# A change to a kernel

A Trainium2 kernel in Tile for eight cores. Each change is traced through the code before it is run; then its result is given, and at the end why.

## The inputs

From the reference program:

~~~python
kernel_name = 'mk_conv_preact_d2_conv_nhwc16_8150a6'
_drawn_inputs = setup_float32
def setup_float32(seed: int = 0):
    np.random.seed(seed)
    _w = jnp.asarray
    def _rec_inputs():
        import jax
        import jax.numpy as jnp
        _gk = jax.random.key(0)
        x = -7.109e-05 + 0.9999 * jax.random.normal(jax.random.fold_in(_gk, 1), (64, 256, 256, 16), jnp.float32)
        return x
    x = _rec_inputs()
    def _L0_conv_setup():
        import jax, jax.numpy as jnp
        import numpy as np
        from jax import lax
        N, H, W, C = (64, 256, 256, 16)
        O, K = (16, 3)
        key = jax.random.key(0)
        k_in, k_u, k_v, k_w = jax.random.split(key, 4)
        u = jax.random.normal(k_u, (O, K), dtype=jnp.float32) * np.sqrt(2.0 / (O + K)).astype(np.float32)
        v = jax.random.normal(k_v, (O, K), dtype=jnp.float32) * np.sqrt(2.0 / (O + K)).astype(np.float32)
        w = jax.random.normal(k_w, (O, C), dtype=jnp.float32) * np.sqrt(2.0 / (O + C)).astype(np.float32)
        b = jnp.zeros((O,), dtype=jnp.float32)
        inputs = jax.random.normal(k_in, (N, H, W, C), dtype=jnp.float32)
        return {'inputs': inputs, 'u': u, 'v': v, 'w': w, 'b': b}
    _L0_conv_all = _L0_conv_setup()
    _L0_conv_in = {k: v for k, v in _L0_conv_all.items() if k in ('u', 'v', 'w', 'b', )}
    del _L0_conv_all
    def _L1_conv_setup():
        import jax, jax.numpy as jnp
        import numpy as np
        from jax import lax
        N, H, W, C = (64, 256, 256, 16)
        O, K = (16, 3)
        key = jax.random.key(0)
        k_in, k_u, k_v, k_w = jax.random.split(key, 4)
        u = jax.random.normal(k_u, (O, K), dtype=jnp.float32) * np.sqrt(2.0 / (O + K)).astype(np.float32)
        v = jax.random.normal(k_v, (O, K), dtype=jnp.float32) * np.sqrt(2.0 / (O + K)).astype(np.float32)
        w = jax.random.normal(k_w, (O, C), dtype=jnp.float32) * np.sqrt(2.0 / (O + C)).astype(np.float32)
        b = jnp.zeros((O,), dtype=jnp.float32)
        inputs = jax.random.normal(k_in, (N, H, W, C), dtype=jnp.float32)
        return {'inputs': inputs, 'u': u, 'v': v, 'w': w, 'b': b}
    _L1_conv_all = _L1_conv_setup()
    _L1_conv_in = {k: v for k, v in _L1_conv_all.items() if k in ('u', 'v', 'w', 'b', )}
    del _L1_conv_all
    return {
        "x": x,
        "L0_conv_u": _L0_conv_in["u"],
        "L0_conv_v": _L0_conv_in["v"],
        "L0_conv_w": _L0_conv_in["w"],
        "L0_conv_b": _L0_conv_in["b"],
        "L1_conv_u": _L1_conv_in["u"],
        "L1_conv_v": _L1_conv_in["v"],
        "L1_conv_w": _L1_conv_in["w"],
        "L1_conv_b": _L1_conv_in["b"],
    }
def setup_float32(seed=0):
    import zlib
    import numpy as np
    out = dict(_drawn_inputs(seed))
    spreads = {'L0_conv_b': (0.0, 0.1), 'L1_conv_b': (0.0, 0.1)}
    factors = {}
    for name, (base, spread) in spreads.items():
        noise = np.random.default_rng([zlib.crc32(name.encode()), seed]).standard_normal(out[name].shape)
        drawn = base * np.exp(spread * noise) if base else spread * noise
        out[name] = jnp.asarray(drawn.astype(out[name].dtype))
    for name, factor in factors.items():
        out[name] = (out[name] * factor).astype(out[name].dtype)
    return out
def setup_inputs():
    return {k: jnp.asarray(v).astype(jnp.bfloat16) for k, v in setup_float32(0).items()}
~~~

## The kernel

This version passes the check below.

~~~python
import numpy as np
from concourse import mybir, bass
from concourse.libnrt import PhysicalAddress, get_dma_mask_from_physical, logical_to_physical_core_id
F32 = mybir.dt.float32
BF = mybir.dt.bfloat16
ALU = mybir.AluOpType
ACTF = mybir.ActivationFunctionType
POOL = mybir.EngineType.Pool
NIMG = 8
def input_shard_spec():
    return {"x": (("core_a", "core_b", "hbm"), None, None, None)}
def _tables():
    p = np.arange(128)
    r, wi, c = p // 64, (p // 16) % 4, p % 16
    mc = (c[:, None] == np.arange(16)[None]).astype(np.float32)
    wo = np.arange(6) - 1
    mu = np.zeros((128, 3, 6), np.float32)
    for j in range(3):
        mu[:, j, :] = (wi[:, None] - wo[None] + 1) == j
    mv = np.zeros((128, 3, 3), np.float32)
    for i in range(3):
        for ro in range(2):
            mv[:, i, ro] = (r - ro + 1) == i
        mv[:, i, 2] = np.where(r == 0, i == 2, i == 0)
    mg = np.zeros((128, 2, 32), np.float32)
    for g in range(8):
        mg[:, :, g * 4 : g * 4 + 4] = ((c // 2) == g)[:, None, None]
    ident = np.eye(128, dtype=np.float32)
    return np.concatenate([a.reshape(128, -1) for a in (mc, mu, mv, mg, ident)], axis=1)
def kernel(tc, ins, outs):
    nc = tc.nc
    x, out = ins["x"], outs[0]
    xv = x[:].rearrange("n (p r) w c -> n p r (w c)", r=2)
    ov = out[:].rearrange("n (p r) w c -> n p r (w c)", r=2)
    pid = nc.sync.partition_id()
    tab = _tables()
    tabd = nc.inline_tensor(tab, name="tables")
    groups = [list(range(8))]
    with (
        tc.sbuf_pool(name="const", bufs=1) as const,
        tc.sbuf_pool(name="xp", bufs=3) as xp,
        tc.sbuf_pool(name="op", bufs=5) as op,
        tc.sbuf_pool(name="sl", bufs=3) as slp,
        tc.sbuf_pool(name="sm", bufs=2) as sm,
        tc.psum_pool(name="ptp", bufs=3) as ptp,
        tc.psum_pool(name="pcv", bufs=2) as pcv,
        tc.psum_pool(name="pst", bufs=1) as pst,
    ):
        nc.scalar.preload_act_table(ACTF.Sqrt)
        X = {}
        def load(k):
            X[k] = xp.tile([128, 2, 4096], BF, name="ximg")
            for h in range(2):
                nc.scalar.dma_start(out=X[k][:, :, h * 2048 : (h + 1) * 2048], in_=xv[k, :, :, h * 2048 : (h + 1) * 2048])
        T = const.tile([128, tab.shape[1]], F32, name="T")
        nc.sync.dma_start(out=T[:], in_=tabd[:])
        load(0)
        us = const.tile([128, 2, 16, 3], BF, name="us")
        vs = const.tile([128, 2, 16, 3], BF, name="vs")
        ws = const.tile([128, 2, 16, 16], BF, name="ws")
        bs = const.tile([128, 2, 16], BF, name="bs")
        for L in range(2):
            for t, nm in ((us, "u"), (vs, "v"), (ws, "w")):
                src = ins[f"L{L}_conv_{nm}"][:, :].flatten().rearrange("(o f) -> o f", o=1)
                nc.sync.dma_start(out=t[:, L].rearrange("p a b -> p (a b)"), in_=src.broadcast_to([128, src.shape[1]]))
            src = ins[f"L{L}_conv_b"][:].rearrange("(o f) -> o f", o=1)
            nc.sync.dma_start(out=bs[:, L], in_=src.broadcast_to([128, 16]))
        o = 0
        mc = T[:, o : o + 16]
        o += 16
        mu = T[:, o : o + 18].rearrange("p (j w) -> p j w", j=3)
        o += 18
        mv = T[:, o : o + 9].rearrange("p (i r) -> p i r", i=3)
        o += 9
        mg = T[:, o : o + 64].rearrange("p (s g) -> p s g", s=2)
        o += 64
        ident = const.tile([128, 128], BF, name="ident")
        nc.vector.tensor_copy(out=ident[:], in_=T[:, o : o + 128])
        ones = const.tile([128, 128], BF, name="ones")
        nc.vector.memset(ones[:], 1.0 / 128)
        onesf = const.tile([128, 128], F32, name="onesf")
        nc.vector.memset(onesf[:], 1.0 / 512)
        epst = const.tile([128, 1], F32, name="epst")
        nc.vector.memset(epst[:], 1e-5)
        XTs = [const.tile([128, 64, 132], BF, name=f"xt{i}") for i in range(2)]
        for xt in XTs:
            nc.gpsimd.memset(xt[:, :, 1:2], 0.0)
            nc.gpsimd.memset(xt[:, :, 130:131], 0.0)
        Ws, brow = [], []
        for L in range(2):
            wm = sm.tile([128, 16, 16], F32, name="wm")
            nc.vector.tensor_tensor(out=wm[:], in0=ws[:, L], in1=mc.unsqueeze(1).broadcast_to([128, 16, 16]), op=ALU.mult)
            A = sm.tile([128, 16], F32, name="A")
            nc.vector.tensor_reduce(out=A[:], in_=wm[:], op=ALU.add, axis=mybir.AxisListType.X)
            U = sm.tile([128, 6, 16], F32, name="U")
            V = sm.tile([128, 3, 16], F32, name="V")
            for dst, m, src, n in ((U, mu, us, 6), (V, mv, vs, 3)):
                for j in range(3):
                    a = m[:, j, :].unsqueeze(2).broadcast_to([128, n, 16])
                    b = src[:, L, :, j].unsqueeze(1).broadcast_to([128, n, 16])
                    if j == 0:
                        nc.vector.tensor_tensor(out=dst[:], in0=a, in1=b, op=ALU.mult)
                    else:
                        t = sm.tile([128, 6, 16], F32, name="tmpw")
                        nc.vector.tensor_tensor(out=t[:, :n], in0=a, in1=b, op=ALU.mult)
                        nc.vector.tensor_tensor(out=dst[:], in0=dst[:], in1=t[:, :n], op=ALU.add)
            nc.vector.tensor_tensor(out=V[:], in0=V[:], in1=A[:].unsqueeze(1).broadcast_to([128, 3, 16]), op=ALU.mult)
            W = const.tile([128, 3, 6, 16], BF, name=f"W{L}")
            for rr in range(3):
                nc.vector.tensor_tensor(out=W[:, rr], in0=U[:], in1=V[:, rr].unsqueeze(1).broadcast_to([128, 6, 16]), op=ALU.mult)
            br = const.tile([128, 32, 16], BF, name=f"br{L}")
            nc.vector.tensor_copy(out=br[:], in_=bs[:, L].unsqueeze(1).broadcast_to([128, 32, 16]))
            Ws.append(W)
            brow.append(br)
        def stats(bn, xt, half):
            v = xt[:].rearrange("p r (w c) -> p r w c", c=16)
            for g in range(8):
                nc.vector.bn_stats(out=bn[:, g, half, :], in_=v[:, :, half * 128 : (half + 1) * 128, 2 * g : 2 * g + 2])
        def finish_stats(bn):
            t = bn[:].rearrange("p g h (e s) -> p (g h e) s", s=3)
            sq = sm.tile([128, 32], F32, name="sq")
            nc.vector.tensor_tensor(out=sq[:], in0=t[:, :, 1], in1=t[:, :, 1], op=ALU.mult)
            st = sm.tile([128, 2, 32], F32, name="st")
            nc.vector.tensor_copy(out=st[:, 0], in_=t[:, :, 1])
            nc.vector.scalar_tensor_tensor(out=st[:, 1], in0=t[:, :, 2], scalar=1.0 / 256, in1=sq[:], op0=ALU.mult, op1=ALU.add)
            ps = pst.tile([128, 2, 32], F32, name="pstat")
            nc.tensor.matmul(ps[:].rearrange("p a b -> p (a b)"), lhsT=onesf[:], rhs=st[:].rearrange("p a b -> p (a b)"), start=True, stop=True)
            pr = sm.tile([128, 2, 32], F32, name="pr")
            nc.vector.tensor_tensor(out=pr[:], in0=ps[:], in1=mg, op=ALU.mult)
            me = sm.tile([128, 2], F32, name="me")
            nc.vector.tensor_reduce(out=me[:], in_=pr[:], op=ALU.add, axis=mybir.AxisListType.X)
            var = sm.tile([128, 1], F32, name="var")
            nc.vector.scalar_tensor_tensor(out=var[:], in0=me[:, 0:1], scalar=me[:, 0:1], in1=me[:, 1:2], op0=ALU.mult, op1=ALU.subtract)
            nc.vector.tensor_scalar(out=var[:], in0=var[:], scalar1=-1.0, scalar2=0.0, op0=ALU.mult, op1=ALU.max)
            sd = sm.tile([128, 1], F32, name="sd")
            nc.scalar.activation(out=sd[:], in_=var[:], func=ACTF.Sqrt, bias=epst[:])
            rs = sm.tile([128, 1], F32, name="rs")
            nc.vector.reciprocal(out=rs[:], in_=sd[:])
            nb = sm.tile([128, 1], F32, name="nb")
            nc.vector.scalar_tensor_tensor(out=nb[:], in0=me[:, 0:1], scalar=-1.0, in1=rs[:], op0=ALU.mult, op1=ALU.mult)
            return rs, nb
        def transposes(xt, XT, rs, nb):
            for i in range(8):
                tp = ptp.tile([128, 8, 128], BF, name="tp")
                for b in range(8):
                    for r in range(2):
                        nc.tensor.transpose(out=tp[64 * r : 64 * r + 64, b], in_=xt[:, r, (8 * i + b) * 64 : (8 * i + b + 1) * 64], identity=ident[:])
                nc.scalar.activation(out=XT[:, 8 * i : 8 * i + 8, 2:130], in_=tp[:], func=ACTF.Identity, scale=rs[:], bias=nb[:])
        def conv(L, g, XT):
            ps = pcv.tile([128, 2, 512], F32, name="cps")
            W = Ws[L]
            for ro in range(2):
                nc.tensor.matmul(ps[:, ro], lhsT=ones[:], rhs=brow[L][:].rearrange("p a b -> p (a b)"), start=True, stop=False, skip_group_check=True)
            jobs = []
            for bi in range(-1, 9):
                b = 8 * g + bi
                if not 0 <= b < 64:
                    continue
                a, z = max(-1, -4 * bi), min(4, 31 - 4 * bi)
                jobs.append((b, (4 * bi + a) * 16, (4 * bi + z + 1) * 16, a + 1, z + 2))
            for b, c0, c1, a, z in jobs:
                for ro in range(2):
                    nc.tensor.matmul(ps[:, ro, c0:c1], lhsT=XT[:, b, 2:130], rhs=W[:, ro, a:z].rearrange("p a b -> p (a b)"), start=False, stop=False, skip_group_check=True)
            for n, (b, c0, c1, a, z) in enumerate(jobs):
                last = n == len(jobs) - 1
                nc.tensor.matmul(ps[:, 0, c0:c1], lhsT=XT[64:128, b, 1:129], rhs=W[64:128, 2, a:z].rearrange("p a b -> p (a b)"), start=False, stop=last, skip_group_check=True)
                nc.tensor.matmul(ps[:, 1, c0:c1], lhsT=XT[0:64, b, 3:131], rhs=W[0:64, 2, a:z].rearrange("p a b -> p (a b)"), start=False, stop=last, skip_group_check=True)
            return ps
        def gather(k, q, oc):
            slot = slp.tile([128, 7, 2, 1024], BF, name="slot")
            with tc.collective(replica_groups=groups, sems=1, shared_outs=[slot[:]], alternate_barrier_sems=True) as cc:
                for arm in tc.SwitchCoreId([POOL]):
                    rank = arm.logical % 8
                    base = arm.logical - rank
                    phys = [logical_to_physical_core_id(base + r, arm.node_id_4, trn_type="TRN2") for r in range(8)]
                    me = arm.pa.phys
                    if rank == 0:
                        cc.wait_entry_barrier(synchronizes=[slot[:]])
                        tot = sum(bin(get_dma_mask_from_physical(phys[r], me)).count("1") for r in range(1, 8))
                        cc.wait_inc(cc.sems[0], tot, acquire=[slot[:]])
                    else:
                        pa = PhysicalAddress.from_phys(phys[0], node_id=arm.node_id_4)
                        cc.remote_dma(
                            slot[:, rank - 1],
                            oc[:],
                            remote_sem=cc.sems[0],
                            pid=pa.pnc,
                            routing_id=pa.rid,
                            dma_engine_mask=get_dma_mask_from_physical(me, phys[0]),
                        )
            with tc.If(pid == 0):
                nc.sync.dma_start(out=ov[k, :, :, q * 1024 : (q + 1) * 1024], in_=oc[:])
                for r in range(1, 8):
                    nc.sync.dma_start(out=ov[r * NIMG + k, :, :, q * 1024 : (q + 1) * 1024], in_=slot[:, r - 1])
        bn0 = sm.tile([128, 8, 2, 6], F32, name="bn")
        for h in range(2):
            stats(bn0, X[0], h)
        for k in range(NIMG):
            if k + 1 < NIMG:
                load(k + 1)
            for L in range(2):
                XT = XTs[L]
                rs, nb = finish_stats(bn0)
                transposes(X[k], XT, rs, nb)
                if L == 0:
                    bn0 = sm.tile([128, 8, 2, 6], F32, name="bn")
                elif k + 1 < NIMG:
                    bn0 = sm.tile([128, 8, 2, 6], F32, name="bn")
                    for h in range(2):
                        stats(bn0, X[k + 1], h)
                for g in range(8):
                    ps = conv(L, g, XT)
                    sl = slice(g * 512, (g + 1) * 512)
                    if L == 0:
                        nc.vector.scalar_tensor_tensor(out=X[k][:, :, sl], in0=ps[:], scalar=0.0, in1=X[k][:, :, sl], op0=ALU.max, op1=ALU.add)
                        if g in (3, 7):
                            stats(bn0, X[k], g // 4)
                    else:
                        if g % 2 == 0:
                            oc = op.tile([128, 2, 1024], BF, name="oc")
                        nc.vector.scalar_tensor_tensor(out=oc[:, :, (g % 2) * 512 : (g % 2 + 1) * 512], in0=ps[:], scalar=0.0, in1=X[k][:, :, sl], op0=ALU.max, op1=ALU.add)
                        if g % 2 == 1:
                            gather(k, g // 2, oc)
~~~

## The check

Each version is built for the chip and then run in the instruction-level simulator with its race detector on. The run must end, and the outputs must be finite and agree with the reference within bounds. A version can fail by a data race, a semaphore race, a deadlock, NaN or inf, wrong values, a read of memory that it has not written, or a refusal by the build. The simulator fills memory that was never written with NaN and refuses most reads of bytes that still belong to an earlier tile. Tile gives a tile its slot at its first write; tiles of one tag take their slots in the order in which the code first writes them, while other ready work may be reordered; a deadlock over slots is found when the kernel is built.

## Change 1, to the kernel above

~~~diff
--- before.py
+++ after.py
@@ -1,3 +1,4 @@
+from contextlib import ExitStack
 import numpy as np
 from concourse import mybir, bass
 from concourse.libnrt import PhysicalAddress, get_dma_mask_from_physical, logical_to_physical_core_id
@@ -6,9 +7,9 @@
 ALU = mybir.AluOpType
 ACTF = mybir.ActivationFunctionType
 POOL = mybir.EngineType.Pool
-NIMG = 8
+PERIODS = 9
 def input_shard_spec():
-    return {"x": (("core_a", "core_b", "hbm"), None, None, None)}
+    return {}
 def _tables():
     p = np.arange(128)
     r, wi, c = p // 64, (p // 16) % 4, p % 16
@@ -30,41 +31,63 @@
 def kernel(tc, ins, outs):
     nc = tc.nc
     x, out = ins["x"], outs[0]
-    xv = x[:].rearrange("n (p r) w c -> n p r (w c)", r=2)
     ov = out[:].rearrange("n (p r) w c -> n p r (w c)", r=2)
     pid = nc.sync.partition_id()
     tab = _tables()
     tabd = nc.inline_tensor(tab, name="tables")
     groups = [list(range(8))]
+    def image(k, r):
+        if k < 4:
+            return 8 * k + r
+        if k < 8:
+            return 31 + 7 * (k - 4) + r if r else None
+        return {1: 61, 2: 62, 3: 63, 4: 60}.get(r)
+    def image_index(k):
+        if k < 4:
+            return pid + 8 * k
+        if k < 8:
+            return pid + (31 + 7 * (k - 4))
+        return (pid & 3) + 60
     with (
         tc.sbuf_pool(name="const", bufs=1) as const,
-        tc.sbuf_pool(name="xp", bufs=3) as xp,
-        tc.sbuf_pool(name="op", bufs=5) as op,
-        tc.sbuf_pool(name="sl", bufs=3) as slp,
+        tc.sbuf_pool(name="xp", bufs=4) as xp,
+        tc.sbuf_pool(name="op", bufs=4) as op,
         tc.sbuf_pool(name="sm", bufs=2) as sm,
-        tc.psum_pool(name="ptp", bufs=3) as ptp,
-        tc.psum_pool(name="pcv", bufs=2) as pcv,
-        tc.psum_pool(name="pst", bufs=1) as pst,
+        tc.psum_pool(name="ptp", bufs=2) as ptp,
+        tc.psum_pool(name="pcv", bufs=3) as pcv,
+        ExitStack() as late,
     ):
+        setup_pool = tc.sbuf_pool(name="setup", bufs=1)
+        su = setup_pool.__enter__()
         nc.scalar.preload_act_table(ACTF.Sqrt)
         X = {}
-        def load(k):
+        def load(k, parts):
             X[k] = xp.tile([128, 2, 4096], BF, name="ximg")
-            for h in range(2):
-                nc.scalar.dma_start(out=X[k][:, :, h * 2048 : (h + 1) * 2048], in_=xv[k, :, :, h * 2048 : (h + 1) * 2048])
-        T = const.tile([128, tab.shape[1]], F32, name="T")
-        nc.sync.dma_start(out=T[:], in_=tabd[:])
-        load(0)
-        us = const.tile([128, 2, 16, 3], BF, name="us")
-        vs = const.tile([128, 2, 16, 3], BF, name="vs")
-        ws = const.tile([128, 2, 16, 16], BF, name="ws")
-        bs = const.tile([128, 2, 16], BF, name="bs")
+            src = x[bass.ds(image_index(k), 1)].rearrange("n (p r) w c -> (n p) r (w c)", r=2)
+            def go():
+                n = 4096 // parts
+                for h in range(parts):
+                    nc.sync.dma_start(out=X[k][:, :, h * n : (h + 1) * n], in_=src[:, :, h * n : (h + 1) * n])
+            if k < 4:
+                go()
+            else:
+                with tc.If(pid > 0):
+                    go()
+        load(0, 4)
+        T = su.tile([128, tab.shape[1]], F32, name="T")
+        nc.scalar.dma_start(out=T[:], in_=tabd[:])
+        us = su.tile([128, 2, 16, 3], BF, name="us")
+        vs = su.tile([128, 2, 16, 3], BF, name="vs")
+        ws = su.tile([128, 2, 16, 16], BF, name="ws")
+        bs = su.tile([128, 2, 16], BF, name="bs")
         for L in range(2):
             for t, nm in ((us, "u"), (vs, "v"), (ws, "w")):
                 src = ins[f"L{L}_conv_{nm}"][:, :].flatten().rearrange("(o f) -> o f", o=1)
-                nc.sync.dma_start(out=t[:, L].rearrange("p a b -> p (a b)"), in_=src.broadcast_to([128, src.shape[1]]))
+                nc.scalar.dma_start(out=t[:, L].rearrange("p a b -> p (a b)"), in_=src.broadcast_to([128, src.shape[1]]))
             src = ins[f"L{L}_conv_b"][:].rearrange("(o f) -> o f", o=1)
-            nc.sync.dma_start(out=bs[:, L], in_=src.broadcast_to([128, 16]))
+            nc.scalar.dma_start(out=bs[:, L], in_=src.broadcast_to([128, 16]))
+        for k in range(1, 4):
+            load(k, 2)
         o = 0
         mc = T[:, o : o + 16]
         o += 16
@@ -72,59 +95,77 @@
         o += 18
         mv = T[:, o : o + 9].rearrange("p (i r) -> p i r", i=3)
         o += 9
-        mg = T[:, o : o + 64].rearrange("p (s g) -> p s g", s=2)
+        mgt = const.tile([128, 2, 32], F32, name="mgt")
+        mg = mgt[:]
+        nc.gpsimd.tensor_copy(out=mg, in_=T[:, o : o + 64].rearrange("p (s g) -> p s g", s=2))
         o += 64
         ident = const.tile([128, 128], BF, name="ident")
-        nc.vector.tensor_copy(out=ident[:], in_=T[:, o : o + 128])
+        nc.gpsimd.tensor_copy(out=ident[:], in_=T[:, o : o + 128])
         ones = const.tile([128, 128], BF, name="ones")
-        nc.vector.memset(ones[:], 1.0 / 128)
+        nc.gpsimd.memset(ones[:], 1.0 / 128)
         onesf = const.tile([128, 128], F32, name="onesf")
-        nc.vector.memset(onesf[:], 1.0 / 512)
+        nc.gpsimd.memset(onesf[:], 1.0 / 512)
         epst = const.tile([128, 1], F32, name="epst")
-        nc.vector.memset(epst[:], 1e-5)
+        nc.gpsimd.memset(epst[:], 1e-5)
+        sts = [const.tile([128, 2, 8, 4], F32, name=f"st{i}") for i in range(2)]
+        for t in sts:
+            nc.gpsimd.memset(t[:], 0.0)
+        junk = const.tile([128, 2, 128, 2], BF, name="junk")
         XTs = [const.tile([128, 64, 132], BF, name=f"xt{i}") for i in range(2)]
         for xt in XTs:
             nc.gpsimd.memset(xt[:, :, 1:2], 0.0)
             nc.gpsimd.memset(xt[:, :, 130:131], 0.0)
         Ws, brow = [], []
         for L in range(2):
-            wm = sm.tile([128, 16, 16], F32, name="wm")
-            nc.vector.tensor_tensor(out=wm[:], in0=ws[:, L], in1=mc.unsqueeze(1).broadcast_to([128, 16, 16]), op=ALU.mult)
-            A = sm.tile([128, 16], F32, name="A")
+            wm = su.tile([128, 16, 16], F32, name="wm")
+            nc.gpsimd.tensor_tensor(out=wm[:], in0=ws[:, L], in1=mc.unsqueeze(1).broadcast_to([128, 16, 16]), op=ALU.mult)
+            A = su.tile([128, 16], F32, name="A")
             nc.vector.tensor_reduce(out=A[:], in_=wm[:], op=ALU.add, axis=mybir.AxisListType.X)
-            U = sm.tile([128, 6, 16], F32, name="U")
-            V = sm.tile([128, 3, 16], F32, name="V")
+            U = su.tile([128, 6, 16], F32, name="U")
+            V = su.tile([128, 3, 16], F32, name="V")
             for dst, m, src, n in ((U, mu, us, 6), (V, mv, vs, 3)):
                 for j in range(3):
                     a = m[:, j, :].unsqueeze(2).broadcast_to([128, n, 16])
                     b = src[:, L, :, j].unsqueeze(1).broadcast_to([128, n, 16])
                     if j == 0:
-                        nc.vector.tensor_tensor(out=dst[:], in0=a, in1=b, op=ALU.mult)
+                        nc.gpsimd.tensor_tensor(out=dst[:], in0=a, in1=b, op=ALU.mult)
                     else:
-                        t = sm.tile([128, 6, 16], F32, name="tmpw")
-                        nc.vector.tensor_tensor(out=t[:, :n], in0=a, in1=b, op=ALU.mult)
-                        nc.vector.tensor_tensor(out=dst[:], in0=dst[:], in1=t[:, :n], op=ALU.add)
-            nc.vector.tensor_tensor(out=V[:], in0=V[:], in1=A[:].unsqueeze(1).broadcast_to([128, 3, 16]), op=ALU.mult)
+                        t = su.tile([128, 6, 16], F32, name="tmpw")
+                        nc.gpsimd.tensor_tensor(out=t[:, :n], in0=a, in1=b, op=ALU.mult)
+                        nc.gpsimd.tensor_tensor(out=dst[:], in0=dst[:], in1=t[:, :n], op=ALU.add)
+            nc.gpsimd.tensor_tensor(out=V[:], in0=V[:], in1=A[:].unsqueeze(1).broadcast_to([128, 3, 16]), op=ALU.mult)
             W = const.tile([128, 3, 6, 16], BF, name=f"W{L}")
             for rr in range(3):
-                nc.vector.tensor_tensor(out=W[:, rr], in0=U[:], in1=V[:, rr].unsqueeze(1).broadcast_to([128, 6, 16]), op=ALU.mult)
+                nc.gpsimd.tensor_tensor(out=W[:, rr], in0=U[:], in1=V[:, rr].unsqueeze(1).broadcast_to([128, 6, 16]), op=ALU.mult)
             br = const.tile([128, 32, 16], BF, name=f"br{L}")
-            nc.vector.tensor_copy(out=br[:], in_=bs[:, L].unsqueeze(1).broadcast_to([128, 32, 16]))
+            nc.gpsimd.tensor_copy(out=br[:], in_=bs[:, L].unsqueeze(1).broadcast_to([128, 32, 16]))
             Ws.append(W)
             brow.append(br)
-        def stats(bn, xt, half):
+        setup_pool.__exit__(None, None, None)
+        slp = late.enter_context(tc.sbuf_pool(name="sl", bufs=3, reuse_waits="tile"))
+        NACT = 4
+        def stat_ops(bn, st, xt, half, nact):
             v = xt[:].rearrange("p r (w c) -> p r w c", c=16)
-            for g in range(8):
-                nc.vector.bn_stats(out=bn[:, g, half, :], in_=v[:, :, half * 128 : (half + 1) * 128, 2 * g : 2 * g + 2])
-        def finish_stats(bn):
-            t = bn[:].rearrange("p g h (e s) -> p (g h e) s", s=3)
+            def one(g):
+                src = v[:, :, half * 128 : (half + 1) * 128, 2 * g : 2 * g + 2]
+                if g < 8 - nact:
+                    nc.vector.bn_stats(out=bn[:, g, half, :], in_=src)
+                else:
+                    nc.scalar.activation(out=junk[:], in_=src, func=ACTF.Identity, scale=1.0 / 256, accum_out=st[:, 0, g, half : half + 1])
+                    nc.scalar.activation(out=junk[:], in_=src, func=ACTF.Square, scale=1.0 / 16, accum_out=st[:, 1, g, half : half + 1])
+            order = [g for p in zip(range(8 - nact), range(8 - nact, 8)) for g in p] if nact == 4 else list(range(8))
+            return [lambda g=g: one(g) for g in order]
+        def finish_stats(bn, st, nact):
+            n = 8 - nact
+            t = bn[:, :n].rearrange("p g h (e s) -> p (g h e) s", s=3)
+            s0 = st[:, 0, :n].rearrange("p g k -> p (g k)")
+            s1 = st[:, 1, :n].rearrange("p g k -> p (g k)")
+            nc.vector.tensor_copy(out=s0, in_=t[:, :, 1])
             sq = sm.tile([128, 32], F32, name="sq")
-            nc.vector.tensor_tensor(out=sq[:], in0=t[:, :, 1], in1=t[:, :, 1], op=ALU.mult)
-            st = sm.tile([128, 2, 32], F32, name="st")
-            nc.vector.tensor_copy(out=st[:, 0], in_=t[:, :, 1])
-            nc.vector.scalar_tensor_tensor(out=st[:, 1], in0=t[:, :, 2], scalar=1.0 / 256, in1=sq[:], op0=ALU.mult, op1=ALU.add)
-            ps = pst.tile([128, 2, 32], F32, name="pstat")
-            nc.tensor.matmul(ps[:].rearrange("p a b -> p (a b)"), lhsT=onesf[:], rhs=st[:].rearrange("p a b -> p (a b)"), start=True, stop=True)
+            nc.vector.tensor_tensor(out=sq[:, : 4 * n], in0=t[:, :, 1], in1=t[:, :, 1], op=ALU.mult)
+            nc.vector.scalar_tensor_tensor(out=s1, in0=t[:, :, 2], scalar=1.0 / 256, in1=sq[:, : 4 * n], op0=ALU.mult, op1=ALU.add)
+            ps = ptp.tile([128, 2, 32], F32, name="pstat", tag="tp")
+            nc.tensor.matmul(ps[:].rearrange("p a b -> p (a b)"), lhsT=onesf[:], rhs=st[:].rearrange("p a g b -> p (a g b)"), start=True, stop=True)
             pr = sm.tile([128, 2, 32], F32, name="pr")
             nc.vector.tensor_tensor(out=pr[:], in0=ps[:], in1=mg, op=ALU.mult)
             me = sm.tile([128, 2], F32, name="me")
@@ -139,13 +180,12 @@
             nb = sm.tile([128, 1], F32, name="nb")
             nc.vector.scalar_tensor_tensor(out=nb[:], in0=me[:, 0:1], scalar=-1.0, in1=rs[:], op0=ALU.mult, op1=ALU.mult)
             return rs, nb
-        def transposes(xt, XT, rs, nb):
-            for i in range(8):
-                tp = ptp.tile([128, 8, 128], BF, name="tp")
-                for b in range(8):
-                    for r in range(2):
-                        nc.tensor.transpose(out=tp[64 * r : 64 * r + 64, b], in_=xt[:, r, (8 * i + b) * 64 : (8 * i + b + 1) * 64], identity=ident[:])
-                nc.scalar.activation(out=XT[:, 8 * i : 8 * i + 8, 2:130], in_=tp[:], func=ACTF.Identity, scale=rs[:], bias=nb[:])
+        def transposes(i, xt, XT, rs, nb):
+            tp = ptp.tile([128, 8, 128], BF, name="tp")
+            for b in range(8):
+                for r in range(2):
+                    nc.tensor.transpose(out=tp[64 * r : 64 * r + 64, b], in_=xt[:, r, (8 * i + b) * 64 : (8 * i + b + 1) * 64], identity=ident[:])
+            nc.scalar.activation(out=XT[:, 8 * i : 8 * i + 8, 2:130], in_=tp[:], func=ACTF.Identity, scale=rs[:], bias=nb[:])
         def conv(L, g, XT):
             ps = pcv.tile([128, 2, 512], F32, name="cps")
             W = Ws[L]
@@ -167,6 +207,7 @@
                 nc.tensor.matmul(ps[:, 1, c0:c1], lhsT=XT[0:64, b, 3:131], rhs=W[0:64, 2, a:z].rearrange("p a b -> p (a b)"), start=False, stop=last, skip_group_check=True)
             return ps
         def gather(k, q, oc):
+            senders = [r for r in range(1, 8) if image(k, r) is not None]
             slot = slp.tile([128, 7, 2, 1024], BF, name="slot")
             with tc.collective(replica_groups=groups, sems=1, shared_outs=[slot[:]], alternate_barrier_sems=True) as cc:
                 for arm in tc.SwitchCoreId([POOL]):
@@ -174,11 +215,7 @@
                     base = arm.logical - rank
                     phys = [logical_to_physical_core_id(base + r, arm.node_id_4, trn_type="TRN2") for r in range(8)]
                     me = arm.pa.phys
-                    if rank == 0:
-                        cc.wait_entry_barrier(synchronizes=[slot[:]])
-                        tot = sum(bin(get_dma_mask_from_physical(phys[r], me)).count("1") for r in range(1, 8))
-                        cc.wait_inc(cc.sems[0], tot, acquire=[slot[:]])
-                    else:
+                    if rank in senders:
                         pa = PhysicalAddress.from_phys(phys[0], node_id=arm.node_id_4)
                         cc.remote_dma(
                             slot[:, rank - 1],
@@ -188,36 +225,67 @@
                             routing_id=pa.rid,
                             dma_engine_mask=get_dma_mask_from_physical(me, phys[0]),
                         )
+                    else:
+                        cc.wait_entry_barrier(synchronizes=[slot[:]])
+                        if rank == 0:
+                            tot = sum(bin(get_dma_mask_from_physical(phys[r], me)).count("1") for r in senders)
+                            cc.wait_inc(cc.sems[0], tot, acquire=[slot[:]])
             with tc.If(pid == 0):
-                nc.sync.dma_start(out=ov[k, :, :, q * 1024 : (q + 1) * 1024], in_=oc[:])
-                for r in range(1, 8):
-                    nc.sync.dma_start(out=ov[r * NIMG + k, :, :, q * 1024 : (q + 1) * 1024], in_=slot[:, r - 1])
-        bn0 = sm.tile([128, 8, 2, 6], F32, name="bn")
-        for h in range(2):
-            stats(bn0, X[0], h)
-        for k in range(NIMG):
-            if k + 1 < NIMG:
-                load(k + 1)
-            for L in range(2):
-                XT = XTs[L]
-                rs, nb = finish_stats(bn0)
-                transposes(X[k], XT, rs, nb)
+                if image(k, 0) is not None:
+                    nc.sync.dma_start(out=ov[image(k, 0), :, :, q * 1024 : (q + 1) * 1024], in_=oc[:])
+                for r in senders:
+                    nc.sync.dma_start(out=ov[image(k, r), :, :, q * 1024 : (q + 1) * 1024], in_=slot[:, r - 1])
+        BN = {}
+        def bnt(key):
+            BN[key] = sm.tile([128, 8, 2, 6], F32, name=f"bn{key[1]}")
+            return BN[key]
+        def layer(L, k):
+            XT = XTs[L]
+            nact = NACT if L == 0 else 0
+            norm = {}
+            oc = {}
+            def first():
+                norm["s"] = finish_stats(BN.pop((k, L)), sts[L], nact)
                 if L == 0:
-                    bn0 = sm.tile([128, 8, 2, 6], F32, name="bn")
-                elif k + 1 < NIMG:
-                    bn0 = sm.tile([128, 8, 2, 6], F32, name="bn")
-                    for h in range(2):
-                        stats(bn0, X[k + 1], h)
-                for g in range(8):
-                    ps = conv(L, g, XT)
-                    sl = slice(g * 512, (g + 1) * 512)
-                    if L == 0:
-                        nc.vector.scalar_tensor_tensor(out=X[k][:, :, sl], in0=ps[:], scalar=0.0, in1=X[k][:, :, sl], op0=ALU.max, op1=ALU.add)
-                        if g in (3, 7):
-                            stats(bn0, X[k], g // 4)
-                    else:
-                        if g % 2 == 0:
-                            oc = op.tile([128, 2, 1024], BF, name="oc")
-                        nc.vector.scalar_tensor_tensor(out=oc[:, :, (g % 2) * 512 : (g % 2 + 1) * 512], in0=ps[:], scalar=0.0, in1=X[k][:, :, sl], op0=ALU.max, op1=ALU.add)
-                        if g % 2 == 1:
-                            gather(k, g // 2, oc)
+                    bnt((k, 1))
+                transposes(0, X[k], XT, *norm["s"])
+            def step(g):
+                if g < 7:
+                    transposes(g + 1, X[k], XT, *norm["s"])
+                ps = conv(L, g, XT)
+                sl = slice(g * 512, (g + 1) * 512)
+                if L == 0:
+                    nc.vector.scalar_tensor_tensor(out=X[k][:, :, sl], in0=ps[:], scalar=0.0, in1=X[k][:, :, sl], op0=ALU.max, op1=ALU.add)
+                    if g in (3, 7):
+                        for f in stat_ops(BN[k, 1], sts[1], X[k], g // 4, 0):
+                            f()
+                else:
+                    if g % 2 == 0:
+                        oc["t"] = op.tile([128, 2, 1024], BF, name="oc")
+                    o = oc["t"]
+                    nc.vector.scalar_tensor_tensor(out=o[:, :, (g % 2) * 512 : (g % 2 + 1) * 512], in0=ps[:], scalar=0.0, in1=X[k][:, :, sl], op0=ALU.max, op1=ALU.add)
+                    if g % 2 == 1:
+                        gather(k, g // 2, o)
+            return [first] + [lambda g=g: step(g) for g in range(8)]
+        def stats0(k):
+            bnt((k, 0))
+            return stat_ops(BN[k, 0], sts[0], X[k], 0, NACT) + stat_ops(BN[k, 0], sts[0], X[k], 1, NACT)
+        for f in stats0(0):
+            f()
+        for f in layer(0, 0):
+            f()
+        for f in stats0(1):
+            f()
+        for k in range(PERIODS):
+            if 1 <= k and k + 3 < PERIODS:
+                load(k + 3, 2)
+            b = layer(1, k)
+            a = layer(0, k + 1) if k + 1 < PERIODS else []
+            s0 = stats0(k + 2) if k + 2 < PERIODS else []
+            for i in range(max(len(a), len(b) + 1)):
+                if i < len(a):
+                    a[i]()
+                if 1 <= i <= len(b):
+                    b[i - 1]()
+                for f in s0[2 * i : 2 * i + 2]:
+                    f()
~~~

### Trace

1. Diff in order, no judgement.
- `NIMG` becomes `PERIODS = 9`; `input_shard_spec` becomes empty.
- `image` and `image_index` map a period and a core to an image of the whole `x`.
- Pools: `xp` 3 to 4, `op` 5 to 4, `ptp` 3 to 2, `pcv` 2 to 3, `pst` removed, a `setup` pool closed early, `sl` opened late with `reuse_waits="tile"`.
- `load` reads a register offset on `nc.sync`, and for k of 4 or more sits in `tc.If(pid > 0)`.
- Setup arithmetic moves from VectorE to GpSimd; `mgt`, `sts` and `junk` are new.
- `stat_ops` sends half of the layer 0 groups to ScalarE; `pstat` shares tag `tp`.
- `gather` gets `senders`; the non-senders only wait for the entry barrier.
- The main loop interleaves layer 1 of image k with layer 0 of image k+1 and the stats of k+2.

2. Image cover. Periods 0 to 3 give 8k+r, images 0 to 31. Period 4 gives 31+r for r=1..7, so 32 to 38; period 7 gives 52+r, so 53 to 59. Period 8 gives 61, 62, 63, 60 for ranks 1 to 4. All 64 appear once. `image_index(8)` is `(pid & 3) + 60`: pid 1 gives 61 and pid 4 gives 60, agreeing with `image`; pid 7 gives 63, in bounds. `pid` comes from `nc.sync`, and the loads issue there too.

3. SBUF bytes per partition. Const: 256 (`mgt`) + 256 + 256 + 512 + 32 + 512 (`sts`) + 1024 (`junk`) + 33792 (`XTs`) + 1152 (`W`) + 2048 (`br`) = 39840. `xp` is 65536, `op` 16384, `sm` about 2624, `sl` 3 x 28672 = 86016. The total is 210400. The Trainium skill's SBUF page gives 224 KiB less 16 KiB of DMA scratch, which is 212992. It fits by about 2,400, provided that `sl` takes over the 4480 bytes of `setup`. The exit stands before `late.enter_context(...)`, so the reuse is available. The remote writes into those bytes follow the entry barrier, with `shared_outs=[slot[:]]` naming the tile.

4. PSUM. `tp` is 8 x 128 bf16, 2 KiB, one bank; `pstat` shares the tag; two banks. `cps` is 4 KiB, two banks, times three: six. Eight in all, so it fits.

5. Statistics scale. Is the ScalarE sum commensurate with `bn_stats`? One half covers 2 x 128 x 2 = 512 values. `bn_stats` leaves two means over 256; their sum is sum/256. ScalarE uses `scale=1.0 / 256` for the sum and (x/16) squared for x²/256. These match. Entries 2 and 3 of groups 4 to 7 stay at the zero from `nc.gpsimd.memset(t[:], 0.0)`. With n=4, `s0` holds 16 values and `t[:, :, 1]` holds 4 x 2 x 2 = 16. For layer 1 n=8 and both are 32. `bn0` groups 4 to 7 are never written, but `bn[:, :n]` never reads them.

6. Reuse of `sts[0]`. In period k, i=0, `a[0]` runs `finish_stats` for image k+1 and reads `sts[0]`; `s0[0:2]` for image k+2 is emitted afterwards. The dependency is a tracked write after read. The 16 ops of `s0` end at i=7, before the next `a[0]`.

7. GpSimd operands. The moved tensor ops read `T`, `us`, `ws` and write SBUF; none touches PSUM. `mg` is read by VectorE from `mgt`, filled before `setup` closes.

8. Slot order. `rs` and `nb` have two slots: a's pair at i=0 and b's at i=1. In the next period a's pair needs the old a pair, last used at i=7. `bn0`: image k+2 and image k+1 are two live tiles in two slots. `bn1` likewise. `ptp` tiles alternate, and each earlier reader precedes the next first write in code order. No cycle appears.

9. Convolution reach. `step(g)` emits transposes g+1 before conv g, and conv g needs blocks 8g-1 to 8g+8. For g=0 that is blocks 0 to 8, with block 8 from transposes 1. For g=7 it ends at 63. In place updates of `sl` g come after transposes g have read those columns.

10. Gather counts. In period 8 `senders` is [1,2,3,4]; rank 0 waits for the masks of these four, and ranks 5 to 7 take `wait_entry_barrier`. Only slot entries 0 to 3 are read afterwards. In periods 4 to 7 all seven send, and only core 0's own store is skipped. Increments and waits agree on what is printed.

11. Who writes `X[4]` on core 0 before its first read? `load(4, 2)` runs in period 1 and its only writes are `go()` inside `with tc.If(pid > 0)`. Core 0 skips them. The slot is that of `X[0]`: `xp` has four slots, and `X[0]` was last read by `layer(1, 0)` in period 0.

12. Does core 0 also skip the reads? `stats0(4)` in period 2 calls `nc.vector.bn_stats(out=bn[:, g, half, :], in_=src)` and `nc.scalar.activation(out=junk[:], in_=src, ...)` on `X[4]` with no condition. `layer(0, 4)` then transposes `X[4]`, also on every core. Core 0 therefore reads all of `X[4]` while its bytes are those left by `X[0]`. No memset or copy intervenes. The in place update of `X[4]` comes only after those reads.

13. Could that be harmless? The bytes are finite, since `X[0]` was written on core 0, and no `oc` of core 0 reaches `ov` from period 4 on because `image(k, 0)` is None. Values and NaN are thus not at stake. But the check refuses most reads of bytes that still belong to an earlier tile, and this is such a read. Whether the refusal follows the executed branch or the build's record of a first write is not shown; if it follows the record, the read would be tolerated.

14. Weighing. Space, banks, counts, statistics and slot order close. What stays open is core 0 reading `X[4]` in period 2, and `X[5]` to `X[8]` after it, with the writes branched away, on every schedule. The forecast is a refused read of another tile's data; the alternative is a pass if the simulator counts the skipped branch as the write.

Verdict before the run: it reads memory that it has not written, or goes out of bounds (chance of passing: 37 in 100).

### Result

The version read memory that it had not written, or went out of bounds.

~~~text
concourse.bass_interp.WorkerFailure: Worker process crashed during simulation: 1 (exit code 1)
Worker 1 raised RuntimeError: Attempt to read data for sbuf tensor ximg_4217 (id: 79) accessed memory that's potentially conflicting with
- ximg_118 (line 65, id: 6)
~~~

## Trying a fix

Steps 11 and 12 found this. `ximg_4217` is likely `X[4]` and `ximg_118` likely `X[0]`; line 65 is their `xp.tile` call. Nothing printed ties worker 1 to a core. The repair here writes every `ximg` on core 0; its indices 31, 38, 45, 52 and 60 are valid.

~~~diff
--- before.py
+++ after.py
@@ -69,9 +69,5 @@
                 for h in range(parts):
                     nc.sync.dma_start(out=X[k][:, :, h * n : (h + 1) * n], in_=src[:, :, h * n : (h + 1) * n])
-            if k < 4:
-                go()
-            else:
-                with tc.If(pid > 0):
-                    go()
+            go()
         load(0, 4)
         T = su.tile([128, tab.shape[1]], F32, name="T")
~~~

Every core now writes both halves of every `ximg` before the unconditional statistics and transposes, for periods 4 to 8 alike. Core 0 computes on a spare image whose result neither it nor a sender stores. Space and semaphore counts do not change. The remaining risk is a later fault hidden by the early stop, in the period 8 collective or the reused setup bytes, or that worker 1 is a core whose load ran. Chance of passing: 85 in 100.

The patched version passed the check.

The run bears out that writing `ximg` on every core ends the refusal, and neither fault named as a risk showed; the patched version was not run on a chip. The patch cures the fault. It gives up one part of the change: core 0 now loads five images whose results are not stored. A `memset` of the tile on core 0, in place of the load, was another place to mend; it was not run.

## Why change 1 failed

The deciding rule comes from the check's text: the simulator refuses most reads of bytes that still belong to an earlier tile. A load that one core branches away gives that core no data in the new tile, whatever the other cores write. Before the change, `load` had no condition and every core wrote all of `X[k]` before its statistics and transposes.

By the code, this read would not change the stored results on a chip: from period 4 on `image(k, 0)` is None, so no `oc` of core 0 is stored or sent. The stale bytes are finite old activations. Not run on a chip.

The trace in hindsight. Steps 11 and 12 decided it. Recounted: image cover, 39840 of const, 210400 in all, about 2,400 spare, eight PSUM banks and 512 values per half all hold.

Two statements of step 1 are false, without effect on the verdict. It says that the non-senders only wait for the entry barrier, but rank 0 is a non-sender and also calls `cc.wait_inc`, as step 10 has it. It says that the setup arithmetic moves from VectorE to GpSimd, but the `nc.vector.tensor_reduce` of `wm` stays on VectorE. Step 13 left open whether the refusal follows the executed branch; the failing result and the pass of the patched version together indicate that a write skipped on one core does not excuse that core's read. Step 3's remark on remote writes into the former `setup` bytes rested on a quoted argument, not on a traced order.

To carry over. When a load becomes conditional on the core, check that every read of that tile is under the same condition, or that the core that skips the load writes the tile in some other way before it reads it.
